# A change to a kernel

A Trainium2 kernel in raw Bass. Each change is traced through the code before it is run; then its result is given, and at the end why.

## The inputs

From the reference program:

~~~python
kernel_name = 'mk_flamingo_gated_d2_seqx_r8_4fc3f5'
~~~

The reference program's inputs, by name, type and shape:

~~~text
x: float32 [16, 128, 128]
ctx_1024: float32 [16, 120, 128]
g_xattn: float32 [2]
g_ffn: float32 [2]
L0_xattn_Wq: float32 [128, 128]
L0_xattn_bq: float32 [128]
L0_xattn_Wk: float32 [128, 128]
L0_xattn_bk: float32 [128]
L0_xattn_Wv: float32 [128, 128]
L0_xattn_bv: float32 [128]
L0_xattn_Wo: float32 [128, 128]
L0_xattn_bo: float32 [128]
L0_ffn_norm_scale: float32 [128]
L0_ffn_wg: float32 [128, 16]
L0_ffn_bg: float32 [16]
L0_ffn_w1: float32 [16, 128, 256]
L0_ffn_b1: float32 [16, 256]
L0_ffn_w2: float32 [16, 128, 128]
L0_ffn_b2: float32 [16, 128]
L1_xattn_Wq: float32 [128, 128]
L1_xattn_bq: float32 [128]
L1_xattn_Wk: float32 [128, 128]
L1_xattn_bk: float32 [128]
L1_xattn_Wv: float32 [128, 128]
L1_xattn_bv: float32 [128]
L1_ffn_W_exp: float32 [128, 512]
L1_ffn_b_exp: float32 [512]
L1_ffn_up_weights: float32 [9, 256, 2, 2]
L1_ffn_up_bias: float32 [512]
L1_ffn_down_weights: float32 [9, 256, 2, 2]
L1_ffn_W_con: float32 [512, 128]
L1_ffn_b_con: float32 [128]
L1_ffn_down_bias: float32 [128]
~~~

## The kernel

This version passes the check below. Parts that the changes do not touch are left out, as marked.

~~~python
from contextlib import ExitStack
import numpy as np
import concourse.bass as bass
from concourse import mybir
F32 = mybir.dt.float32
F32R = mybir.dt.float32r
ALU = mybir.AluOpType
ACT = mybir.ActivationFunctionType
AX = mybir.AxisListType
P = 128
GB = 4
LIMIT = 7.0
ALPHA = 1.702
EPS = 1e-5
GELU_LIMIT = float(LIMIT / (1.0 + np.exp(-ALPHA * LIMIT)))
class Own:
    def __init__(self, eng, sem):
        self.eng, self.sem, self.n, self.base = eng, sem, 0, 0
    def then_wait(self, ins):
        ins.then_inc(self.sem, 1)
        self.n += 1
        self.eng.wait_ge(self.sem, self.base + self.n)
    def mark(self, ins):
        ins.then_inc(self.sem, 1)
        self.n += 1
    def wait(self):
        self.eng.wait_ge(self.sem, self.base + self.n)
def flamingo_layers(nc, a, out):
    NT, NB, D = a["x"].shape
    M = a["ctx_1024"].shape[2]
    E = a["L0_ffn_wg"].shape[1]
    HD = 8
    H = D // HD
    HG = 4
    HR = H // HG
    G = NB // GB
    GT = GB * NT
    HID = a["L1_ffn_W_exp"].shape[1]
    STAGES = a["flies"].shape[0] // 2
# ... lines 40 to 45 stand in the diff
    with ExitStack() as ctx:
        def sb(name, shape, dt=F32):
            return ctx.enter_context(nc.sbuf_tensor(name, shape, dt))
        def sem(name):
            return ctx.enter_context(nc.semaphore(name))
        x_sb = sb("x_sb", [P, NB, D])
        xr = sb("xr", [P, NB, D])
        v_all = sb("v_all", [M, NB, 2 * D])
        v1_all = v_all[:, :, D:2 * D]
# ... lines 55 to 59 left out
        stats = sb("stats", [P, NB, 6])
        mean = sb("mean", [P, NB])
        rr = sb("rr", [P, 2, NB])
        rstd, rms = rr[:, 0, :], rr[:, 1, :]
        warm = sb("warm", [P, 2])
        rings = sb("rings", [P, 7, 2, GT])
        ident = sb("ident", [P, P])
# ... lines 67 to 72 left out
        rows = sb("rows", [P, 5 * D + 4 + E])
# ... lines 74 to 81 left out
        tg = sb("tg", [P, 4])
# ... lines 83 to 86 left out
        xn = sb("xn", [P, GB, D])
        xnt = sb("xnt", [P, GT])
        kt_row = sb("kt_row", [P, G, GB * M])
        qt_row = sb("qt_row", [P, 2, GT])
# ... lines 91 to 130 left out
        cs = sb("cs", [P, 5, 2, NB])
        minus_half = sb("minus_half", [P, 1])
        bw = sb("bw", [P, 2, 2 * HID])
# ... lines 134 to 136 left out
        ubs = sb("ubs", [HC, 3, P])
        ubx = sb("ubx", [P, 3, HC])
        ubw = sb("ubw", [HC, (STAGES - 2) * 2 * P])
# ... lines 140 to 146 stand in the diff
        OF = (2, 3, 0, 1)
        def score_bank(b, n):
            return bank[(HG * b + n) % 3]
        def turned_bank(b, gg):
            return bank[3 + (HG * b + gg) % 3]
        names = """ld_x0 ld_x1 ld_x2 ld_x3 ld_wa ld_wb ld_kb ld_small ld_w2 ld_moe ld_ffn ld_ub ctx_ld0 ctx_ld1 ctx_ld2 ctx_ld3 id_rdy consts qs_zero which_rdy ks_fill pick_rdy
            tanh_rdy xr_rdy xn_rdy xn_turned bvb_rdy bo_mm v1_rdy xnt_rdy
            k0_mm kt_rdy k1_mm k1_rdy v_mm v_rdy q_mm qt_rdy ks_ld0 ks_ld1 qs_ld0 qs_ld1
            s_mm nt_rdy nt_turned mxr_rdy mx_ld0 mx_ld1 bo_rdy st_mm exp_rdy v_st pv_mm ot_rdy ot_turned on_rdy on_turned ont_rdy o_mm x1_rdy
# ... lines 156 to 164 stand in the diff
        def pipelined(eng, body):
            for g in range(G):
                body(g)
        def first(g):
            return isinstance(g, int) and g == 0
        def last(g):
            return isinstance(g, int) and g == G - 1
        def high(g):
            return xhl[:, :, :].rearrange("p s c -> p (s c)")[:, bass.ds((g % 2) * 2 * GT, GT)]
        def low(g):
            return xhl[:, :, :].rearrange("p s c -> p (s c)")[:, bass.ds((g % 2) * 2 * GT + GT, GT)]
        block = ctx.enter_context(nc.Block())
        @block.sync
        def _(sp):
# ... lines 179 to 181 left out
            sp.dma_start(wt[:, 0:4, :], a["weights"][:, 0:4, :]).then_inc(s["ld_wa"], 16)
            rows_in(0)
            sp.dma_start(wt[:, 4:NW, :], a["weights"][:, 4:NW, :]).then_inc(s["ld_wb"], 16)
# ... lines 185 to 189 left out
            sp.dma_start(ubs[:, 0, :], a["L1_ffn_b_exp"]).then_inc(s["ld_ub"], 16)
            sp.dma_start(ubw[:, :], a["flies_chunks"]).then_inc(s["ld_ub"], 16)
# ... lines 192 to 204 left out
            sp.wait_ge(s["ks_fill"], 1)
            sp.wait_ge(s["kt_rdy"], 1)
            stack_k(0)
            sp.dma_start(wdn[:, :, :].rearrange("p c d -> p (c d)"), a["L1_ffn_W_con"]).then_inc(s["ld_ffn"], 16)
            sp.dma_start(bfly[:, 0, :], a["L1_ffn_W_exp"]).then_inc(s["ld_ffn"], 16)
            sp.dma_start(wg_sb[:, :], a["L0_ffn_wg"]).then_inc(s["ld_moe"], 16)
            sp.dma_start(b2_sb[:, :], a["L0_ffn_b2"]).then_inc(s["ld_moe"], 16)
            sp.wait_ge(s["qs_zero"], 1)
            sp.wait_ge(s["qt_rdy"], 1)
            stack_q(0)
            sp.wait_ge(s["kt_rdy"], 2)
            stack_k(1)
            sp.wait_ge(s["qt_rdy"], 2)
            stack_q(1)
            def stack_max(b):
                sp.wait_ge(s["mxr_rdy"], b + 1)
                sp.dma_start(qs[HD:P:32, (b // GB) % 2, :, b % GB * P:(b % GB + 1) * P], mxr[:, b % 2, :]
                             ).then_inc(s[f"mx_ld{b % 2}"], 16)
            for b in range(NB):
                stack_max(b)
                g = b // GB + 1
                if b == 2:
                    sp.wait_ge(s["xr_rdy"], G)
                    sp.dma_start(w2_sb[:, :, :], a["L0_ffn_w2"]).then_inc(s["ld_w2"], 16)
                if b % GB == 0 and 2 <= g < G:
                    sp.wait_ge(s["kt_rdy"], g + 1)
                    sp.wait_ge(s["st_mm"], (g - 1) * GB * HG)
                    stack_k(g)
# ... lines 233 to 243 stand in the diff
            own.mark(pool.memset(minus_half[:, :], -0.5))
            own.then_wait(pool.memset(ident[:, :], 0.0))
            pool.affine_select(out=ident[:, :], in_=ident[:, :], compare_op=ALU.not_equal, fill=1.0,
                               base=0, pattern=[[-1, P]], channel_multiplier=1).then_inc(s["id_rdy"], 1)
            own.mark(pool.memset(vst[:, :, :, :], 0.0))
            pool.memset(qs[:, :, :, :], 0.0).then_inc(s["qs_zero"], 1)
            own.wait()
# ... lines 251 to 255 left out
            def fetch(n):
                if n < NQ:
                    src = a["L0_ffn_w1"][:, 4 * n:4 * n + 4, :, :]
                    dst = bw[:, n % 2, :].rearrange("p (e t c) -> p e t c", e=4, t=2)
                elif n < NQ + 2 * STAGES:
                    v = a["flies"]
                    src = bass.AP(tensor=v.tensor, offset=v.offset + (n - NQ) * 2 * HID, ap=[[0, P], [1, 2 * HID]])
                    dst = bw[:, n % 2, :]
                else:
                    return
# ... lines 266 to 275 stand in the diff
                v = t[:, 0:width]
                return bass.AP(tensor=v.tensor, offset=v.offset + S,
                               ap=[v.ap[0], [2 * S, width // (2 * S)], [-S, 2], [1, S]])
# ... lines 279 to 282 left out
            def straight(dst, w, src):
                own.mark(pool.tensor_tensor(dst, w, src, ALU.mult))
            def crossed(dst, w, src, S, width):
                own.mark(pool.tensor_tensor(paired(dst, width, S), paired(w, width, S), swapped(src, width, S), ALU.mult))
            def summed(dst, a_, b_):
                own.wait()
                own.then_wait(pool.tensor_tensor(dst, a_, b_, ALU.add))
            inverse_root(1, GB, False)
            pool.wait_ge(s["ld_kb"], 16)
            pool.tensor_copy(bvb[:, :], bcol[:, CV0:CV0 + 1].to_broadcast([P, P])).then_inc(s["bvb_rdy"], 1)
# ... lines 293 to 295 left out
            pool.tensor_scalar(b1c[:, :], b1_in[:, 1, :], 1.0, None, ALU.add).then_inc(s["b1_rdy"], 1)
            for q in range(NQ):
# ... lines 298 to 301 left out
                ins = pool.tensor_tensor(lo, src, hi.bitcast(F32), ALU.subtract)
                ins.then_inc(s["w1_split"], 1)
# ... lines 304 to 306 left out
            for g in range(G):
                rows_ = slice(g * GB, (g + 1) * GB)
                pool.tensor_tensor(xr[:, rows_, :], x_sb[:, rows_, :],
                                   bcast[:, BO, :].unsqueeze(1).to_broadcast([P, GB, D]), ALU.add).then_inc(s["xr_rdy"], 1)
# ... lines 311 to 326 left out
                pool.tensor_tensor(upb[:, :], ubx[:, 0, :], up_bias, ALU.add).then_inc(s["upb_rdy"], 1)
            def values1(g):
                seqs = slice(g * GB, (g + 1) * GB)
                pool.wait_ge(s["v_rdy"], 2 * G)
                pool.tensor_tensor(v1_all[:, seqs, :], v1_all[:, seqs, :],
                                   bcast[0:M, BV1, :].unsqueeze(1).to_broadcast([M, GB, D]), ALU.add).then_inc(s["v1_rdy"], 1)
            pool.wait_ge(s["ld_ffn"], 16 * 2)
            def stage(k, op):
                n = NQ + k
                w, down = bw[:, n % 2, :], k >= STAGES
                S = 2 ** (2 * STAGES - 1 - k if down else k)
                if k == STAGES:
                    src = wdn[:, :, :].rearrange("p c d -> p (c d)")
                else:
                    src = bfly[:, (k - STAGES if down else k) % 2, :]
                dst = wup[:, :] if k == STAGES - 1 else bfly[:, ((k - STAGES if down else k) + 1) % 2, :]
                if op == 0:
                    fetched(n)
                    straight(bft[:, :], w[:, 0:HID], src)
                if op == 1:
                    crossed(bfx[:, :], w[:, HID:2 * HID], src, S, HID)
                if op == 2:
                    summed(dst, bft[:, :], bfx[:, :])
                    fetch(n + 2)
            for k in range(2 * STAGES - LATE):
                for op in range(3):
                    stage(k, op)
                if k == STAGES:
                    inverse_root(3, HALF, True)
            def remainders(g):
                pool.wait_ge(s["m_xh"], g + 1)
                pool.tensor_tensor(low(g), xnt[:, :], high(g).bitcast(F32), ALU.subtract).then_inc(s["m_xl"], 1)
            def product(g, e):
                n = g * E + e + 1
                pool.wait_ge(s["m_eq"], n)
# ... lines 362 to 389 stand in the diff
                act.dma_start(ctx_t[:, g, :].rearrange("p (b m) -> p b m", b=GB),
                              a["ctx_1024"][:, g * GB:(g + 1) * GB, :]).then_inc(s[f"ctx_ld{g}"], 16)
            context_in(0)
# ... lines 393 to 396 left out
            act.activation(warm[:, 0:1], minus_half[:, :], ACT.Exp)
            def keys(g):
                act.wait_ge(s["k0_mm"], g + 1)
                act.activation(kt_row[:, g, :], bank[4][:, 0:GB * M], ACT.Identity,
                               bias=bcol[:, CK0:CK0 + 1]).then_inc(s["kt_rdy"], 1)
                act.wait_ge(s["k1_mm"], g + 1)
                act.activation(k1_all[:, g * GB * M:(g + 1) * GB * M], bank[5][:, 0:GB * M], ACT.Identity,
                               bias=bcol[:, CK1:CK1 + 1]).then_inc(s["k1_rdy"], 1)
            def both_values(g):
                for half in range(2):
                    b = g * GB + 2 * half
                    act.wait_ge(s["v_mm"], 2 * g + half + 1)
                    act.activation(v_all[:, b:b + 2, :], bank[6 + half][0:M, :].rearrange("p (u d) -> p u d", u=2),
                                   ACT.Copy).then_inc(s["v_rdy"], 1)
            def rows_t(g):
# ... lines 412 to 414 left out
                act.activation(xnt[:, :], bank[3][:, :], ACT.Copy).then_inc(s["xnt_rdy"], 1)
            def queries(g):
                act.wait_ge(s["q_mm"], g + 1)
                act.activation(q_rows[g], bank[2][:, :], ACT.Identity,
                               bias=bcol[:, CQ0:CQ0 + 1]).then_inc(s["qt_rdy"], 1)
# ... lines 420 to 505 left out
            def attn1_xt(g):
                act.wait_ge(s["c_turned"], g + 1)
                act.activation(xct, TP[:, :], ACT.Copy).then_inc(s["c_xnt"], 1)
            def attn1_qt(g):
                act.wait_ge(s["c_q"], g + 1)
                act.activation(qt, TP[:, :], ACT.Identity, bias=bcol[:, CQ1:CQ1 + 1]).then_inc(s["c_qt"], 1)
# ... lines 512 to 516 left out
            def attn1_pt(g):
                act.wait_ge(s["c_p_turned"], g + 1)
                act.activation(p1t, TP[0:M, :], ACT.Copy).then_inc(s["c_pt"], 1)
            def turned_down():
                act.wait_ge(s["wd_turned"], 1)
                act.activation(wdn[:, :, :], TP[:, :].rearrange("p (c d) -> p c d", c=HC), ACT.Copy).then_inc(s["wd_rdy"], 1)
            def mixed(g):
                act.wait_ge(s["m_y"], g * E + E)
                act.activation(ys, SB[0][:, :], ACT.Copy).then_inc(s["m_ys"], 1)
            def mixture(g):
                for e in range(E):
                    n = g * E + e + 1
                    act.wait_ge(s["m_ha"], n)
                    need(act, "m_eq", n - 2)
                    act.activation(esg[:, e % 2, :], SB[1 + e % 2][:, :], ACT.Gelu_apprx_sigmoid,
                                   bias=b1_in[:, 0, e:e + 1]).then_inc(s["m_sg"], 1)
                    act.wait_ge(s["m_hb"], n)
                    need(act, "m_ec", n - 2)
                    act.activation(eb[:, e % 2, :], (SB[3], PK)[e % 2][:, :], ACT.Identity,
                                   bias=b1c[:, e:e + 1]).then_inc(s["m_eb"], 1)
                    if e == LAG - 1 and not first(g):
                        mixed(g - 1)
# ... lines 539 to 545 stand in the diff
                    if e == CQ_AT and not first(g):
                        attn1_qt(g - 1)
                    if e == EXP_AT and not last(g):
                        router_exp(g + 1)
                    if e == EXP_AT and not first(g):
                        attn1_exp(g - 1)
                    if e == CP_AT and not first(g):
# ... lines 553 to 582 stand in the diff
            def keys(g):
                pe.wait_ge(s[f"ctx_ld{g}"], 16)
                if g >= 1:
# ... lines 586 to 590 left out
            def both_values(g):
                for half in range(2):
                    if g >= 1:
                        pe.wait_ge(s["v_rdy"], 2 * g - 1 + half)
                    for u in (2 * half, 2 * half + 1):
                        mm = pe.matmul(bank[6 + half][0:M, (u % 2) * 2 * D:(u % 2 + 1) * 2 * D],
                                       ctx_t[:, g, u * M:(u + 1) * M],
                                       wt[:, WV0:WV0 + 2, :].rearrange("p i c -> p (i c)"), start=True, stop=True)
                    mm.then_inc(s["v_mm"], 1)
            def turn_rows0(g):
# ... lines 601 to 603 left out
                for u in range(GB):
                    mm = pe.transpose(bank[3][:, u * P:(u + 1) * P], xn_all[:, g * GB + u, :], ident[:, :])
                mm.then_inc(s["xn_turned"], 1)
            def queries(g):
# ... lines 608 to 610 left out
                pe.matmul(bank[2][:, :], wt[:, WQ0, :], xnt[:, :], start=True, stop=True).then_inc(s["q_mm"], 1)
# ... lines 612 to 627 left out
            def phase(b, half):
# ... lines 629 to 639 left out
                for r in range(HR):
                    for j in range(2):
                        if 0 <= b < NB:
                            gg = 2 * half + j
                            mm = pe.matmul(turned_bank(b, gg)[0:M, r * P:(r + 1) * P], ks[32 * gg:32 * gg + 32, i, r, mc],
# ... lines 645 to 647 left out
                        if ahead < NB:
                            n = 2 * half + j
                            rows32 = slice(32 * OF[n], 32 * OF[n] + 32)
                            mm = pe.matmul(score_bank(ahead, n)[:, r * M:(r + 1) * M], qs[rows32, ia, r, ta],
# ... lines 652 to 658 left out
            def values(b):
# ... lines 660 to 662 left out
                for half in range(2):
                    for odd in range(2):
                        for j in range(4):
                            h = half * 8 + 2 * j + odd
                            mm = pe.matmul(PO[32 * j:32 * j + 32, half * P:(half + 1) * P], vst[:, b % 2, h, :],
                                           prob[b % 2][:, h % HG, (h // HG) * P:(h // HG + 1) * P],
                                           start=(odd == 0), stop=(odd == 1))
                mm.then_inc(s["pv_mm"], 1)
            def turn_heads(b):
                pe.wait_ge(s["ot_rdy"], b + 1)
                for half in range(2):
                    mm = pe.transpose(PO[:, half * P:(1 + half) * P], ot[:, half * P:(half + 1) * P], ident[:, :])
                mm.then_inc(s["ot_turned"], 1)
            def turn_attn(b):
# ... lines 677 to 679 left out
                pe.transpose(TP[:, 0:P], on[:, :, :].rearrange("p h d -> p (h d)"), ident[:, :]).then_inc(s["on_turned"], 1)
            def project(b):
                pe.wait_ge(s["ont_rdy"], b + 1)
                pe.matmul(TP[:, 0:P], ont[:, :], wt[:, WO0, :], start=True, stop=True).then_inc(s["o_mm"], 1)
            def turn_normed(g):
# ... lines 685 to 688 left out
                for u in range(GB):
                    mm = pe.transpose((SB[0] if first(g) else TP)[:, u * P:(u + 1) * P], xn[:, u, :], ident[:, :])
                mm.then_inc(s["m_turned"], 1)
            def logits(g):
                pe.wait_ge(s["m_xnt"], g + 1)
                for u in range(GB):
                    mm = pe.matmul((SB[0] if first(g) else TP)[:, u * E:(u + 1) * E], xnt[:, u * P:(u + 1) * P], wg_sb[:, :],
                                   start=True, stop=True)
                mm.then_inc(s["m_lg_mm"], 1)
# ... lines 698 to 705 stand in the diff
            phase(-2, 0)
            queries(2)
            both_values(3)
# ... lines 709 to 751 left out
            def up(g, e):
                n = g * E + e + 1
                for branch, bk, read, done in ((0, HA[e % 2], "m_sg", "m_ha"), (1, HB_[e % 2], "m_eb", "m_hb")):
# ... lines 755 to 757 left out
                    pe.matmul(bk[:, :], w1_hi[:, e, branch, :], high(g), start=False, stop=True).then_inc(s[done], 1)
            def gate(g, e):
                need(pe, "m_eq", g * E + e - 1)
                pe.matmul(GBK[e % 2][:, :], pick_e[:, e, :], gt[:, :], start=True, stop=True).then_inc(s["m_gb"], 1)
            def down(g, e):
                if e == 0:
                    need(pe, "m_ys", g)
                    pe.matmul(Y[:, :], b2_sb[:, :], gt[:, :].bitcast(F32), start=True, stop=False,
                              skip_group_check=True)
                pe.wait_ge(s["m_s"], g * E + e + 1)
                pe.matmul(Y[:, :], w2_sb[:, e, :], es[e % len(es)], start=False, stop=(e == E - 1),
# ... lines 769 to 780 stand in the diff
            def attn1_turn(g):
                pe.wait_ge(s["c_xn"], g + 1)
                pe.wait_ge(s["m_x2"], g + 1)
                pe.wait_ge(s["m_lgd"], min(g + 3, G) if isinstance(g, int) else g + 3)
                for u in range(GB):
                    mm = pe.transpose(TP[:, u * P:(u + 1) * P], xc[:, u, :], ident[:, :])
                mm.then_inc(s["c_turned"], 1)
            def attn1_q(g):
                pe.wait_ge(s["c_xnt"], g + 1)
                pe.matmul(TP[:, :], wt[:, WQ1, :], xct, start=True, stop=True).then_inc(s["c_q"], 1)
            def attn1_scores(g):
                pe.wait_ge(s["c_qt"], g + 1)
                for u in range(GB):
                    mm = pe.matmul(TP[:, u * M:(u + 1) * M], qt[:, u * P:(u + 1) * P],
                                   k1_all[:, bass.ds((g * GB + u) * M, M)], start=True, stop=True)
                mm.then_inc(s["c_s"], 1)
            def attn1_p(g):
                pe.wait_ge(s["c_exp"], (g + 1) * GB)
                for u in range(GB):
                    mm = pe.transpose(TP[0:M, u * P:(u + 1) * P], p1[:, u, :], ident[:, :])
                mm.then_inc(s["c_p_turned"], 1)
            def attn1_values(g):
                pe.wait_ge(s["c_pt"], g + 1)
                pe.wait_ge(s["v1_rdy"], g + 1)
                for u in range(GB):
                    mm = pe.matmul(TP[:, u * P:(u + 1) * P], p1t[:, u * P:(u + 1) * P],
                                   v1_all[:, bass.ds(g * GB + u, 1), :], start=True, stop=True)
                mm.then_inc(s["c_pv"], 1)
            def mixture(g):
# ... lines 810 to 812 left out
                for e in range(E):
# ... lines 814 to 819 left out
                    if not first(g) or e >= 2:
                        up(g, e)
                    if e == 0:
                        pe.wait_ge(s["m_gt"], g + 1)
                    gate(g, e)
                    if e == LAG and not first(g):
                        turn_mixed(g - 1)
                    if e == XT_AT and not last(g):
# ... lines 828 to 834 stand in the diff
                    if e == CQ_AT and not first(g):
                        attn1_q(g - 1)
                    if e == CS_AT and not first(g):
                        attn1_scores(g - 1)
                    if e == CP_AT and not first(g):
                        attn1_p(g - 1)
                    if e == CV_AT and not first(g):
# ... lines 842 to 899 stand in the diff
            dve.wait_ge(s["id_rdy"], 1)
            own.then_wait(dve.tensor_reduce(which[:, :], ident[:, :].rearrange("p (g c) -> p c g", c=32), AX.X, ALU.add))
# ... lines 902 to 925 stand in the diff
                own.then_wait(dve.tensor_tensor(rstd_, root, sq, ALU.mult))
            def normed_rows(g):
                for u in range(GB):
                    b = g * GB + u
                    ins = dve.tensor_scalar(xn_all[:, b, :], x_sb[:, b, :], mean[:, b:b + 1], rstd[:, b:b + 1],
                                            ALU.subtract, ALU.mult)
                ins.then_inc(s["xn_rdy"], 1)
# ... lines 933 to 937 left out
            own.wait()
# ... lines 939 to 943 left out
            own.wait()
# ... lines 945 to 948 left out
            def row_bias():
                dve.wait_ge(s["ld_small"], 16)
                dve.wait_ge(s["tanh_rdy"], 1)
                own.then_wait(dve.tensor_scalar(bcast[:, BO, :], bcast[:, BO, :], tg[:, 0:1], None, ALU.mult))
                dve.wait_ge(s["bo_mm"], 1)
                dve.scalar_tensor_tensor(bcast[:, BO, :], bank[5][:, 0:P], tg[:, 0:1], bcast[:, BO, :],
                                         ALU.mult, ALU.add).then_inc(s["bo_rdy"], 1)
            def maxima(b, n):
                dve.wait_ge(s["s_mm"], b * HG + n + 1)
# ... lines 958 to 972 left out
            def norm_rows(g):
                for u in range(GB):
                    b = bass.ds(g * GB + u, 1)
                    ins = dve.tensor_scalar(xn[:, u, :], xr[:, b, :].rearrange("p o d -> p (o d)"),
# ... lines 977 to 987 left out
                dve.tensor_tensor(gw[:, 0, :, :], lg[:, :, :], best, ALU.subtract).then_inc(s["m_lgd"], 1)
# ... lines 989 to 1057 left out
            def rows_again(g):
                for u in range(GB):
                    b = bass.ds(g * GB + u, 1)
                    own.mark(dve.tensor_scalar(xo[:, u, :], xr[:, b, :].rearrange("p o d -> p (o d)"),
                                               mean[:, b], rstd[:, b], ALU.subtract, ALU.mult))
            def residual2(g):
# ... lines 1064 to 1067 left out
                rows = xr[:, bass.ts(g, GB), :]
# ... lines 1069 to 1076 left out
            def attn1_variances(g):
# ... lines 1078 to 1082 left out
                own.wait()
                variances(GB, cst, cmean[:, :])
            def attn1_norm(g, k):
                refined(k + 4, GB, crstd[:, :].unsqueeze(1))
                for u in range(GB):
                    b = bass.ds(g * GB + u, 1)
                    ins = dve.tensor_scalar(xc[:, u, :], xr[:, b, :].rearrange("p o d -> p (o d)"),
                                            cmean[:, u:u + 1], crstd[:, u:u + 1], ALU.subtract, ALU.mult)
                ins.then_inc(s["c_xn"], 1)
# ... lines 1092 to 1099 left out
            def attn1_residual(g):
                own.wait()
                dve.wait_ge(s["c_pv"], g + 1)
                for u in range(GB):
                    row = xr[:, bass.ds(g * GB + u, 1), :].rearrange("p o d -> p (o d)")
                    ins = dve.scalar_tensor_tensor(row, TP[:, u * P:(u + 1) * P], rs1[:, 1, u:u + 1], row,
                                                   ALU.mult, ALU.add)
                ins.then_inc(s["c_x3"], 1)
            def attn1_stats(g):
                dve.wait_ge(s["c_x3"], g + 1)
                dve.tensor_copy(gs[:, 3, 1:2], tg[:, 0:1])
                for u in range(GB):
# ... lines 1112 to 1117 stand in the diff
                    dve.wait_ge(s["m_sg"], n)
                    dve.wait_ge(s["m_gb"], n)
                    need(dve, "m_s", n - 2)
                    dve.scalar_tensor_tensor(eq[:, j, :], esg[:, j, :], GELU_LIMIT, (PQ, PO)[j][:, :],
                                             ALU.min, ALU.mult).then_inc(s["m_eq"], 1)
                    dve.wait_ge(s["m_eb"], n)
                    dve.tensor_scalar(ec[:, j, :], eb[:, j, :], LIMIT + 1.0, 1.0 - LIMIT, ALU.min, ALU.max
                                      ).then_inc(s["m_ec"], 1)
                    if not first(g):
                        if e == LAG - 1:
# ... lines 1128 to 1130 left out
                        if e == LAG + 1:
                            attn1_variances(g - 1)
                        if e == LAG + 3:
                            attn1_norm(g - 1, g)
                        if e == CS_AT:
                            attn1_maxima(g - 1)
                        if e == CP_AT:
                            attn1_sums(g - 1)
                        if e == CV_AT:
# ... lines 1140 to 1145 stand in the diff
                        if e == LAG:
                            norm_rows(g + 1)
                        if e == LG_AT:
                            router_top(g + 1)
                        if e == LG_AT + 1:
                            router_ties(g + 1)
                        if e == LG_AT + 4:
                            router_chosen(g + 1)
                        if e == LG_AT + 5:
                            router_gates(g + 1)
# ... lines 1156 to 1207 stand in the diff
    n = w.shape[1] * 2
    rows = []
    for k, m in enumerate(w):
        v = m.reshape(n // (2 << k), 1 << k, 2, 2)
        one, two = (v[..., 1, 0], v[..., 0, 1]) if transposed else (v[..., 0, 1], v[..., 1, 0])
        rows.append([np.stack([v[..., 0, 0], v[..., 1, 1]], axis=1).reshape(n),
                     np.stack([one, two], axis=1).reshape(n)])
    return np.array(rows)
def laid_out(v):
    up = coefficients(v["L1_ffn_up_weights"], False)
    down = coefficients(v["L1_ffn_down_weights"], True)
# ... lines 1219 to 1257 left out
~~~

## The check

Each version is built for the chip and then run in the instruction-level simulator with its race detector on. The run must end, and the outputs must be finite and agree with the reference within bounds. A version can fail by a data race, a semaphore race, a deadlock, NaN or inf, wrong values, a read of memory that it has not written, or a refusal by the build. The simulator fills memory that was never written with NaN and refuses most reads of bytes that still belong to an earlier tile.

## Change 1, to the kernel above

~~~diff
--- before.py
+++ after.py
@@ -40,6 +40,7 @@
     HC = HID // P
     LAG, XT_AT, LG_AT, CX_AT, CQ_AT, CS_AT, EXP_AT, CP_AT, CV_AT, GT_AT = 3, 6, 7, 8, 9, 10, 11, 12, 13, 15
     LATE = 4
+    NORM4 = 8
     HALF = NB // 2
     SCALE = HD ** -0.5
     assert NT == P and D == P and H == HG * HR
@@ -140,7 +141,11 @@
         wup = sb("wup", [P, HID])
         wdn = sb("wdn", [P, HC, D])
         upb = sb("upb", [P, HC])
-        gh = x_sb[:, :, :].rearrange("p (c b) d -> p c (b d)", c=HC)
+        kt_flat = kt_row[:, :, :].rearrange("p g t -> p (g t)")
+        xns = (xn, rings[:, 0, 1, :].rearrange("p (b d) -> p b d", b=GB))
+        xnts = (xnt[:, :], rings[:, 0, 0, :])
+        hid = ([bw[:, c // 2, c % 2 * GT:(c % 2 + 1) * GT] for c in range(HC)],
+               [qt_row[:, 0, :], qt_row[:, 1, :], kt_flat[:, 0:GT], kt_flat[:, GT:2 * GT]])
         bcd = sb("bcd", [P, D])
         bank = [ctx.enter_context(nc.psum_tensor(f"bank{i}", [P, 512], F32)) for i in range(8)]
         SB, PK, PQ, TP, PO = bank[0:4], bank[4], bank[5], bank[6], bank[7]
@@ -156,9 +161,10 @@
             w1_split b1_rdy
             m_xn m_turned m_xnt m_xh m_xl m_lg_mm m_lgd m_exp m_ghl m_g_turned m_gt m_ha m_hb m_gb m_sg m_eb m_eq
             m_ec m_s m_y m_ys m_ys_turned m_x2 c_xn c_turned c_xnt c_q c_qt c_s c_max c_exp c_p_turned c_pt c_pv c_x3
-            ln2_var ln2_pow d_xn d_turned d_xnt d_h d_g d_o d_x4 d_out dve_own pool_own bw_ld0 bw_ld1
+            ln2_var ln2_pow d_xn d_bias d_turned d_xnt d_h d_g d_o d_x4 d_out dve_own pool_own bw_ld0 bw_ld1
             bf_rdy wd_turned wd_rdy us_rdy ub_turned ub_rdy upb_rdy""".split()
         s = {n: sem(n) for n in names}
+        CH = (SB[1], SB[3], PQ, SB[2], PO)
         def need(eng, name, value):
             if not isinstance(value, int) or value > 0:
                 eng.wait_ge(s[name], value)
@@ -233,11 +239,11 @@
                 if b % GB == 1 and 2 <= g < G:
                     sp.wait_ge(s["qt_rdy"], g + 1)
                     stack_q(g)
-            for g in range(G):
+            for g in range(G + 1):
+                seqs = slice(g * GB, (g + 1) * GB) if g < G - 1 else slice((g + G - 1) * 2, (g + G) * 2)
                 sp.wait_ge(s["d_x4"], g + 1)
-                sp.dma_start(out[:, g * GB:(g + 1) * GB, :],
-                             xr[:, g * GB:(g + 1) * GB, :]).then_inc(s["d_out"], 16)
-            sp.wait_ge(s["d_out"], 16 * G)
+                sp.dma_start(out[:, seqs, :], xr[:, seqs, :]).then_inc(s["d_out"], 16)
+            sp.wait_ge(s["d_out"], 16 * (G + 1))
         @block.gpsimd
         def _(pool):
             own = Own(pool, s["pool_own"])
@@ -266,10 +272,10 @@
                 pool.dma_start(dst, src).then_inc(s[f"bw_ld{n % 2}"], 16)
             def fetched(n):
                 pool.wait_ge(s[f"bw_ld{n % 2}"], 16 * (n // 2 + 1))
-            def inverse_root(k, n, both):
+            def inverse_root(k, n, both, at=0):
                 pool.wait_ge(s["ln2_var"], k)
                 j = 2 if both else 1
-                pool.tensor_tensor(cs[:, 1, 0:j, 0:n], cs[:, 0, 0:j, 0:n],
+                pool.tensor_tensor(cs[:, 1, 0:j, at:at + n], cs[:, 0, 0:j, at:at + n],
                                    minus_half[:, 0:1].unsqueeze(2).to_broadcast([P, j, n]), ALU.pow
                                    ).then_inc(s["ln2_pow"], 1)
             def swapped(t, width, S):
@@ -362,28 +368,40 @@
                 pool.wait_ge(s["m_ec"], n)
                 need(pool, "m_y", n - len(es))
                 pool.tensor_tensor(es[e % len(es)], eq[:, e % 2, :], ec[:, e % 2, :], ALU.mult).then_inc(s["m_s"], 1)
+            def with_biases(g):
+                pool.wait_ge(s["d_xn"], g + 1)
+                rows_ = xr[:, g * GB:(g + 1) * GB, :]
+                pool.tensor_tensor(rows_, rows_, bcd[:, :].unsqueeze(1).to_broadcast([P, GB, D]), ALU.add
+                                   ).then_inc(s["d_bias"], 1)
             def mixture(g):
                 for e in range(E):
                     product(g, e)
-                    if first(g) and e < 3 * LATE:
-                        stage(2 * STAGES - LATE + e // 3, e % 3)
-                    if first(g) and e == 3 * LATE:
+                    if g < G - 1 and e % HG == 1:
+                        i = g * HG + e // HG
+                        stage(2 * STAGES - LATE + i // 3, i % 3)
+                    if g == G - 2 and e == E - 2:
                         pool.tensor_copy(bft[0:1, 0:1], bfly[0:1, STAGES % 2, 0:1]).then_inc(s["bf_rdy"], 1)
                         pool.wait_ge(s["bf_rdy"], 1)
                         up_bias_stages()
-                    if first(g) and e >= 3 * LATE:
-                        values1(e - 3 * LATE)
+                    if first(g) and e >= E - G:
+                        values1(e - E + G)
                     if e == E - 2 and first(g):
                         inverse_root(4, HALF, True)
                     if e == LAG + 2 and not first(g):
                         inverse_root(g + 4, GB, False)
                     if e == XT_AT and not last(g):
                         remainders(g + 1)
+                    if e == NORM4 + 1 and last(g):
+                        inverse_root(G + 4, 2 * GB, False)
+                    if e >= E - 2 and last(g):
+                        with_biases(e - E + 2)
             remainders(0)
             pipelined(pool, mixture)
-            inverse_root(G + 4, 3 * GB, False)
-            inverse_root(G + 5, GB, False)
+            inverse_root(G + 5, GB, False, GB)
             inverse_root(G + 6, GB, False)
+            with_biases(2)
+            inverse_root(G + 7, GB, False)
+            with_biases(3)
         @block.scalar
         def _(act):
             def context_in(g):
@@ -539,7 +557,7 @@
                     if e == XT_AT and not last(g):
                         normed_t(g + 1)
                         high_t(g + 1)
-                    if e == E - 2 and first(g):
+                    if e == 1 and last(g):
                         turned_down()
                     if e == CX_AT and not first(g):
                         attn1_xt(g - 1)
@@ -553,30 +571,41 @@
                         attn1_pt(g - 1)
                     if e == E - 1 and not last(g):
                         gates_t(g + 1)
-            pipelined(act, mixture)
-            mixed(G - 1)
             def hidden_xt(g):
                 act.wait_ge(s["d_turned"], g + 1)
-                act.activation(xnt[:, :], PK[:, :], ACT.Copy).then_inc(s["d_xnt"], 1)
-            def hidden(g):
-                if g >= 1:
-                    act.wait_ge(s["d_o"], g)
-                for c in range(HC):
-                    act.wait_ge(s["d_h"], g * HC + c + 1)
-                    act.activation(gh[:, c, :], SB[c][:, :], ACT.Gelu, bias=upb[:, c:c + 1]).then_inc(s["d_g"], 1)
+                act.activation(xnts[g % 2], (TP if g == 0 else PK)[:, :], ACT.Copy).then_inc(s["d_xnt"], 1)
+            def hidden(g, c):
+                need(act, "d_o", g - 1)
+                act.wait_ge(s["d_h"], g * HC + c + 1)
+                act.activation(hid[g % 2][c], CH[(g * HC + c) % 5][:, :], ACT.Gelu, bias=upb[:, c:c + 1]).then_inc(s["d_g"], 1)
+            def hidden_half(c, i):
+                g, t = G - 1, slice(i * GT // 2, (i + 1) * GT // 2)
+                act.wait_ge(s["d_o"], g - 1)
+                act.wait_ge(s["d_h"], (g + i) * HC + c + 1)
+                act.activation(hid[g % 2][c][:, t], CH[(g * HC + c) % 5][:, t], ACT.Gelu, bias=upb[:, c:c + 1]).then_inc(s["d_g"], 1)
+            pipelined(act, mixture)
             hidden_xt(0)
+            act.wait_ge(s["upb_rdy"], 1)
+            hidden(0, 0)
+            hidden(0, 1)
+            mixed(G - 1)
+            hidden(0, 2)
+            hidden_xt(1)
+            hidden(0, 3)
+            for c in range(HC):
+                hidden(1, c)
             attn1_xt(G - 1)
-            act.wait_ge(s["upb_rdy"], 1)
-            hidden(0)
+            hidden_xt(2)
             attn1_qt(G - 1)
-            hidden_xt(1)
+            act.activation(warm[:, 0:1], minus_half[:, :], ACT.Exp)
             attn1_exp(G - 1)
             attn1_pt(G - 1)
-            hidden(1)
-            hidden_xt(2)
-            hidden(2)
+            for c in range(HC):
+                hidden(2, c)
             hidden_xt(3)
-            hidden(3)
+            for i in range(2):
+                for c in range(HC):
+                    hidden_half(c, i)
         @block.tensor
         def _(pe):
             pe.wait_ge(s["id_rdy"], 1)
@@ -698,8 +727,6 @@
             def turn_gates(g):
                 pe.wait_ge(s["m_ghl"], g + 1)
                 need(pe, "c_x3", g - 1)
-                if g == 1:
-                    pe.wait_ge(s["wd_rdy"], 1)
                 for u in range(GB):
                     mm = pe.transpose((SB[0] if first(g) else TP)[0:2 * E, u * P:(u + 1) * P], ghl[:, u, :], ident[:, :])
                 mm.then_inc(s["m_g_turned"], 1)
@@ -769,12 +796,26 @@
                           skip_group_check=True).then_inc(s["m_y"], 1)
             def turn_mixed(g):
                 pe.wait_ge(s["m_ys"], g + 1)
+                if g == G - 2:
+                    pe.wait_ge(s["wd_rdy"], 1)
+                if last(g):
+                    pe.wait_ge(s["d_xnt"], 1)
                 for u in range(GB):
                     mm = pe.transpose(TP[:, u * P:(u + 1) * P], ys[:, u * P:(u + 1) * P], ident[:, :])
                 mm.then_inc(s["m_ys_turned"], 1)
+            def turn_rows(g):
+                pe.wait_ge(s["d_xn"], g + 1)
+                if g == 0:
+                    pe.wait_ge(s["c_x3"], G - 1)
+                if g >= 2:
+                    pe.wait_ge(s["d_xnt"], g)
+                for u in range(GB):
+                    mm = pe.transpose((TP if g == 0 else PK)[:, u * P:(u + 1) * P], xns[g % 2][:, u, :], ident[:, :])
+                mm.then_inc(s["d_turned"], 1)
             def turn_down():
                 pe.wait_ge(s["bf_rdy"], 1)
-                pe.wait_ge(s["m_lgd"], 2)
+                pe.wait_ge(s["m_gt"], G)
+                pe.wait_ge(s["c_x3"], G - 2)
                 for c in range(HC):
                     mm = pe.transpose(TP[:, c * P:(c + 1) * P], bfly[:, STAGES % 2, c * P:(c + 1) * P], ident[:, :])
                 mm.then_inc(s["wd_turned"], 1)
@@ -828,7 +869,7 @@
                         turn_normed(g + 1)
                     if e == LG_AT and not last(g):
                         logits(g + 1)
-                    if e == E - 2 and first(g):
+                    if e == 1 and last(g):
                         turn_down()
                     if e == CX_AT and not first(g):
                         attn1_turn(g - 1)
@@ -842,58 +883,72 @@
                         attn1_values(g - 1)
                     if e == GT_AT and not last(g):
                         turn_gates(g + 1)
+                    if e == E - 1 and last(g):
+                        turn_rows(0)
                     if e >= LAG:
                         down(g, e - LAG)
                     elif not first(g):
                         down(g - 1, E - LAG + e)
             pipelined(pe, mixture)
-            for e in range(E - LAG, E):
-                down(G - 1, e)
-            pe.wait_ge(s["c_x3"], G - 1)
+            def hidden_in(g, c):
+                pe.wait_ge(s["d_xnt"], g + 1)
+                need(pe, "d_g", g * HC + c - 4)
+                pe.matmul(CH[(g * HC + c) % 5][:, :], wup[:, c * P:(c + 1) * P], xnts[g % 2], start=True,
+                          stop=True).then_inc(s["d_h"], 1)
+            def hidden_half(c, i):
+                g, t = G - 1, slice(i * GT // 2, (i + 1) * GT // 2)
+                pe.wait_ge(s["d_xnt"], g + 1)
+                need(pe, "d_g", g * HC + c - 4)
+                pe.matmul(CH[(g * HC + c) % 5][:, t], wup[:, c * P:(c + 1) * P], xnts[g % 2][:, t], start=True,
+                          stop=True).then_inc(s["d_h"], 1)
+            def hidden_out(g, us):
+                pe.wait_ge(s["d_g"], (g + 1) * HC + (HC if g == G - 1 and 3 in us else 0))
+                if us[0] == 0:
+                    need(pe, "d_x4", g)
+                for u in us:
+                    for c in range(HC):
+                        mm = pe.matmul(SB[0][:, u * P:(u + 1) * P], hid[g % 2][c][:, u * P:(u + 1) * P], wdn[:, c, :],
+                                       start=(c == 0), stop=(c == HC - 1))
+                if 3 in us or g == G - 1:
+                    mm.then_inc(s["d_o"], 1)
+            every = range(GB)
+            pe.wait_ge(s["m_sg"], G * E - 1)
+            hidden_in(0, 0)
+            down(G - 1, E - 3)
+            pe.wait_ge(s["m_eb"], G * E - 1)
+            hidden_in(0, 1)
+            down(G - 1, E - 2)
+            pe.wait_ge(s["m_eq"], G * E - 1)
+            hidden_in(0, 2)
+            down(G - 1, E - 1)
+            pe.wait_ge(s["m_sg"], G * E)
+            hidden_in(0, 3)
+            pe.wait_ge(s["m_eb"], G * E)
+            turn_rows(1)
             turn_mixed(G - 1)
             pe.wait_ge(s["m_eq"], G * E)
-            def turn_rows(g):
-                pe.wait_ge(s["d_xn"], g + 1)
-                if g >= 1:
-                    pe.wait_ge(s["d_xnt"], g)
-                for u in range(GB):
-                    mm = pe.transpose(PK[:, u * P:(u + 1) * P], xn[:, u, :], ident[:, :])
-                mm.then_inc(s["d_turned"], 1)
-            def hidden_in(g):
-                pe.wait_ge(s["d_xnt"], g + 1)
+            for c in range(HC):
+                hidden_in(1, c)
+            pe.wait_ge(s["wd_rdy"], 1)
+            hidden_out(0, every)
+            attn1_turn(G - 1)
+            turn_rows(2)
+            attn1_q(G - 1)
+            hidden_out(1, every[:1])
+            attn1_scores(G - 1)
+            hidden_out(1, every[1:])
+            attn1_p(G - 1)
+            hidden_in(2, 0)
+            attn1_values(G - 1)
+            for c in range(1, HC):
+                hidden_in(2, c)
+            hidden_out(2, every)
+            turn_rows(3)
+            for i in range(2):
                 for c in range(HC):
-                    if g >= 1:
-                        pe.wait_ge(s["d_g"], (g - 1) * HC + c + 1)
-                    pe.matmul(SB[c][:, :], wup[:, c * P:(c + 1) * P], xnt[:, :], start=True,
-                              stop=True).then_inc(s["d_h"], 1)
-            def hidden_out(g):
-                pe.wait_ge(s["d_g"], (g + 1) * HC)
-                if g >= 1:
-                    pe.wait_ge(s["d_x4"], g)
-                else:
-                    pe.wait_ge(s["wd_rdy"], 1)
-                for u in range(GB):
-                    for c in range(HC):
-                        mm = pe.matmul(PO[:, u * P:(u + 1) * P], gh[:, c, u * P:(u + 1) * P], wdn[:, c, :],
-                                       start=(c == 0), stop=(c == HC - 1))
-                mm.then_inc(s["d_o"], 1)
-            turn_rows(0)
-            hidden_in(0)
-            attn1_turn(G - 1)
-            attn1_q(G - 1)
-            turn_rows(1)
-            attn1_scores(G - 1)
-            hidden_in(1)
-            attn1_p(G - 1)
-            attn1_values(G - 1)
-            hidden_out(0)
-            turn_rows(2)
-            hidden_in(2)
-            hidden_out(1)
-            turn_rows(3)
-            hidden_in(3)
-            hidden_out(2)
-            hidden_out(3)
+                    hidden_half(c, i)
+            hidden_out(3, every[:2])
+            hidden_out(3, every[2:])
         @block.vector
         def _(dve):
             own = Own(dve, s["dve_own"])
@@ -902,24 +957,25 @@
             dve.tensor_tensor(which2[:, :], which[0:32, 0:E], which[0:32, E:2 * E], ALU.add).then_inc(s["which_rdy"], 1)
             own.then_wait(dve.tensor_copy(ks[:, 0, :, :], which[:, HD:HD + 1].unsqueeze(2).to_broadcast([P, HR, GB * M])))
             dve.tensor_copy(ks[:, 1, :, :], ks[:, 0, :, :]).then_inc(s["ks_fill"], 1)
-            def variances(n, stat, mean_, both=False):
+            def variances(n, stat, mean_, both=False, at=0):
+                c = slice(at, at + n)
                 own.mark(dve.tensor_tensor(mean_, stat[:, :, 1], stat[:, :, 4], ALU.add))
-                own.mark(dve.tensor_tensor(cs[:, 2, 0, 0:n], stat[:, :, 1], stat[:, :, 4], ALU.subtract))
-                own.mark(dve.tensor_tensor(cs[:, 3, 0, 0:n], stat[:, :, 2], stat[:, :, 5], ALU.add))
+                own.mark(dve.tensor_tensor(cs[:, 2, 0, c], stat[:, :, 1], stat[:, :, 4], ALU.subtract))
+                own.mark(dve.tensor_tensor(cs[:, 3, 0, c], stat[:, :, 2], stat[:, :, 5], ALU.add))
                 own.wait()
                 own.mark(dve.tensor_scalar(mean_, mean_, 0.5, None, ALU.mult))
-                own.mark(dve.tensor_tensor(cs[:, 2, 0, 0:n], cs[:, 2, 0, 0:n], cs[:, 2, 0, 0:n], ALU.mult))
-                own.mark(dve.tensor_scalar(cs[:, 3, 0, 0:n], cs[:, 3, 0, 0:n], 1.0 / D, EPS, ALU.mult, ALU.add))
+                own.mark(dve.tensor_tensor(cs[:, 2, 0, c], cs[:, 2, 0, c], cs[:, 2, 0, c], ALU.mult))
+                own.mark(dve.tensor_scalar(cs[:, 3, 0, c], cs[:, 3, 0, c], 1.0 / D, EPS, ALU.mult, ALU.add))
                 own.wait()
-                ins = dve.scalar_tensor_tensor(cs[:, 0, 0, 0:n], cs[:, 2, 0, 0:n], 0.25, cs[:, 3, 0, 0:n],
+                ins = dve.scalar_tensor_tensor(cs[:, 0, 0, c], cs[:, 2, 0, c], 0.25, cs[:, 3, 0, c],
                                                ALU.mult, ALU.add)
                 if both:
                     own.then_wait(ins)
-                    ins = dve.tensor_scalar(cs[:, 0, 1, 0:n], cs[:, 0, 0, 0:n], 1.0 + EPS, -EPS, ALU.mult, ALU.add)
+                    ins = dve.tensor_scalar(cs[:, 0, 1, c], cs[:, 0, 0, c], 1.0 + EPS, -EPS, ALU.mult, ALU.add)
                 ins.then_inc(s["ln2_var"], 1)
-            def refined(k, n, rstd_, j=1):
+            def refined(k, n, rstd_, j=1, at=0):
                 dve.wait_ge(s["ln2_pow"], k)
-                root, sq, v = cs[:, 1, 0:j, 0:n], cs[:, 4, 0:j, 0:n], cs[:, 0, 0:j, 0:n]
+                root, sq, v = (cs[:, i, 0:j, at:at + n] for i in (1, 4, 0))
                 own.then_wait(dve.tensor_tensor(sq, root, root, ALU.mult))
                 own.then_wait(dve.tensor_tensor(sq, sq, v, ALU.mult))
                 own.then_wait(dve.tensor_scalar(sq, sq, -0.5, 1.5, ALU.mult, ALU.add))
@@ -1112,6 +1168,20 @@
                     b = bass.ds(g * GB + u, 1)
                     own.mark(dve.bn_stats(stats[:, b, :].rearrange("p o s -> p (o s)"),
                                           xr[:, b, :].rearrange("p o d -> p (o d)")))
+            def normed(g):
+                own.wait()
+                need(dve, "d_turned", g - 1)
+                for u in range(GB):
+                    b = g * GB + u
+                    ins = dve.tensor_scalar(xns[g % 2][:, u, :], xr[:, b, :], mean[:, b:b + 1], rstd[:, b:b + 1],
+                                            ALU.subtract, ALU.mult)
+                ins.then_inc(s["d_xn"], 1)
+            def residual4(g, us):
+                rows = xr[:, g * GB + us[0]:g * GB + us[-1] + 1, :]
+                dve.wait_ge(s["d_bias"], g + 1)
+                dve.wait_ge(s["d_o"], g + 1 + (1 if g == G - 1 and 3 in us else 0))
+                dve.scalar_tensor_tensor(rows, SB[0][:, us[0] * P:(us[-1] + 1) * P].rearrange("p (b d) -> p b d", b=len(us)),
+                                         tg[:, 3:4], rows, ALU.mult, ALU.add).then_inc(s["d_x4"], 1)
             def mixture(g):
                 for e in range(E):
                     j, n = e % 2, g * E + e + 1
@@ -1140,6 +1210,17 @@
                             attn1_residual(g - 1)
                         if e == E - 1:
                             attn1_stats(g - 1)
+                    if last(g):
+                        if e == NORM4:
+                            own.wait()
+                            variances(2 * GB, stats[:, 0:2 * GB, :], mean[:, 0:2 * GB])
+                        if e == NORM4 + 3:
+                            refined(G + 4, 2 * GB, rr[:, 0:1, 0:2 * GB])
+                            normed(0)
+                        if e == NORM4 + 4:
+                            normed(1)
+                        if e == NORM4 + 6:
+                            rows_again(g)
                     if e == 1 and g == 1:
                         refined(4, HALF, rr[:, :, HALF:NB], 2)
                     if not last(g):
@@ -1156,52 +1237,27 @@
             mixture(0)
             for g in range(1, G):
                 mixture(g)
-            def normed(g):
-                own.wait()
-                if g >= 1:
-                    dve.wait_ge(s["d_turned"], g)
-                for u in range(GB):
-                    b = g * GB + u
-                    ins = dve.tensor_scalar(xn[:, u, :], xr[:, b, :], mean[:, b:b + 1], rstd[:, b:b + 1],
-                                            ALU.subtract, ALU.mult)
-                ins.then_inc(s["d_xn"], 1)
-            def with_biases(g):
-                dve.wait_ge(s["d_xn"], g + 1)
-                rows = xr[:, g * GB:(g + 1) * GB, :]
-                own.mark(dve.tensor_tensor(rows, rows, bcd[:, :].unsqueeze(1).to_broadcast([P, GB, D]), ALU.add))
-            def residual4(g):
-                rows = xr[:, g * GB:(g + 1) * GB, :]
-                own.wait()
-                dve.wait_ge(s["d_o"], g + 1)
-                dve.scalar_tensor_tensor(rows, PO[:, :].rearrange("p (b d) -> p b d", b=GB), tg[:, 3:4], rows,
-                                         ALU.mult, ALU.add).then_inc(s["d_x4"], 1)
-            done = 3 * GB
-            rows_again(G - 1)
+            two, three, every = 2 * GB, 3 * GB, range(GB)
             own.wait()
-            variances(done, stats[:, 0:done, :], mean[:, 0:done])
-            refined(G + 4, done, rr[:, 0:1, 0:done])
-            normed(0)
+            variances(GB, stats[:, two:three, :], mean[:, two:three], at=GB)
             residual2(G - 1)
             attn1_variances(G - 1)
-            attn1_norm(G - 1, G + 1)
-            normed(1)
-            with_biases(0)
+            refined(G + 5, GB, rr[:, 0:1, two:three], at=GB)
+            attn1_norm(G - 1, G + 2)
+            normed(2)
+            residual4(0, every)
             attn1_maxima(G - 1)
-            with_biases(1)
             attn1_sums(G - 1)
+            residual4(1, every)
             attn1_residual(G - 1)
-            residual4(0)
-            normed(2)
             attn1_stats(G - 1)
             own.wait()
-            variances(GB, stats[:, done:NB, :], mean[:, done:NB])
-            refined(G + 6, GB, rr[:, 0:1, done:NB])
+            variances(GB, stats[:, three:NB, :], mean[:, three:NB])
+            refined(G + 7, GB, rr[:, 0:1, three:NB])
             normed(3)
-            with_biases(2)
-            with_biases(3)
-            residual4(1)
-            residual4(2)
-            residual4(3)
+            residual4(2, every)
+            residual4(3, every[:2])
+            residual4(3, every[2:])
 def by_row_groups(v):
     return v.reshape((4, 4, 8) + v.shape[1:]).swapaxes(0, 1).swapaxes(1, 2).reshape(v.shape)
 def coefficients(w, transposed):
~~~

### Trace

1. The diff, hunk by hunk.
- `NORM4 = 8` is added.
- `gh` is removed; `xns`, `xnts`, `hid` alias `xn`, `xnt`, `rings[:, 0]`, `bw`, `qt_row`, `kt_row`.
- Semaphore `d_bias`; bank ring `CH` = banks 1, 3, 5, 2, 7.
- Sync: G+1 stores.
- `inverse_root`, `variances`, `refined` get a column offset `at` into `cs`.
- Pool: late stages spread over g < G-1, `bf_rdy` moves to g = G-2, `with_biases` moves here.
- Scalar: `turned_down` moves to last g; new tail.
- Tensor: `wd_rdy` wait moves to `turn_mixed`; `turn_rows(0)` uses TP; `hidden_out` writes SB[0]; half matmuls.
- Vector: `normed(0)`, `normed(1)`, `rows_again` move into last g; `residual4` reads SB[0].

2. Sizes. `ld_x0..3` and `both_values(3)` give G = 4, NB = 16, GT = 512, HC = 4. `values1(e - 3 * LATE)` for four groups gave E = 16. Stores: slices 0:4, 4:8, 8:12, then g = 3 gives 12:14, g = 4 gives 14:16. `d_x4` gets five increments, `d_out` 80. Stages: i = 0..11 over g = 0..2, the last sum at g = 2, e = 13, before `bf_rdy` at e = 14. These counts agree.

3. `ln2_var` / `ln2_pow`. In g = 3: `attn1_variances(2)` at e = 4 is 7, NORM4 is 8, then the tail gives 9 (`at=GB`), 10, 11. Pool waits 7, 8, 9 (`GB` offset), 10, 11. `refined(9, at=GB)` uses columns 4:8, `attn1_norm(3, 6)` waits 10 on columns 0:4. Does variance 9 overwrite columns still read by pow 8? `refined(8)` waited `ln2_pow >= 8` and ended in `then_wait`. Each variance from 10 on follows a wait for the previous pow on its columns.

4. `with_biases` on Pool writes `xr` after `d_xn >= g+1`, so after the reads of `normed`; `residual4` waits `d_bias`. This tensor_tensor add in SBUF is legal on GpSimd. The writer of `bcd` is left out.

5. TP (bank 6) in g = 3. `turn_down` at e = 1 waits `m_gt >= 4` and `c_x3 >= 2`, the last two readers. `turn_mixed(2)` waits `wd_rdy`. `turn_rows(0)` waits `c_x3 >= 3`. `turn_mixed(3)` waits `d_xnt >= 1`. `attn1_turn(3)` waits `m_x2 >= 4`. Each write named here follows its reader by a direct wait.

6. CH against the mixture. `hidden_in(0,0)` to bank 1 after `m_sg >= 63` (e = 14 reads SB[1]); bank 3 after `m_eb >= 63`; bank 5 after `m_eq >= 63`; bank 2 after `m_sg >= 64`; PK after `m_eb >= 64`; bank 7, index 4, after `m_eq >= 64`. Index k ≥ 5 needs `d_g >= k-4`, the reader of index k-5. All five banks are covered for whole matmuls.

7. SB[0]. `hidden_out(0)` waits `d_g >= 4`; Scalar issued `mixed(3)` before `hidden(0, 2)`, and `turn_mixed(3)` waited `m_ys >= 4` earlier on Tensor. `hidden_out(g)` waits `d_x4 >= g`. Each u closes its group over c before the next start, so clearing the bank's bits loses no sum.

8. `xns`, `xnts`, `hid`. `normed(0)` writes `xn` at e = 11; its last reader `turn_normed(3)` lies in g = 2, behind the router chain. `hidden_xt(2)` writes `xnt` after `d_turned >= 3`; `turn_rows(2)` comes after `hidden_out(0)`, which waited `d_g >= 4`. `hidden_xt(3)` follows `hidden_out(2)` likewise. `hidden` waits `d_o >= g-1` before reusing `hid`. `bw` was last read at g = 2 on Pool, and `upb_rdy` follows. Whether `ys`, `es`, `xct`, `qt` or `xo` alias `rings[:, 0]`, `qt_row` or `kt_row` is defined in lines left out.

9. The halves of g = 3 on CH. Indices 12..15 are banks 5, 2, 7, 1. For i = 1 Tensor writes columns 256:512 of the bank whose columns 0:256 Scalar reads for i = 0. Waits: `need(pe, "d_g", g * HC + c - 4)` gives 8, 9, 10, 11 for both halves. `hidden_out(2)` already waited `d_g >= 12`, so all eight matmuls issue freely. Scalar's read of bank 5 half 0 starts at `d_h >= 13` and raises `d_g` to 13 when done. The fifth matmul, bank 5 half 1, follows three other matmuls and waits only for 8. Nothing places it after `d_g >= 13`. The Trainium skill, "PSUM — Partial Sum Buffer", states that two engines on one bank and quadrant collide even at disjoint columns, and that guarding goes by bank, not address. All 128 partitions are used. The same holds for banks 2, 7 and 1.

10. The halves on SB[0]. `hidden_out(3, every[:2])` waits `d_g >= 16`, `d_x4 >= 3`, writes columns 0:256, raises `d_o` to 4. `residual4(3, every[:2])` waits `d_o >= 4` and reads those columns on Vector. `hidden_out(3, every[2:])` waits `d_g >= 20` only, since `us[0] == 0` is false, and writes columns 256:512 of bank 0. No `d_x4 >= 4` wait separates that write from the Vector read: a second unordered pair in one bank.

11. Deadlock. Tensor in g = 3, e = 15 needs `d_xn >= 1` (Vector e = 11) and `c_x3 >= 3` (e = 13), both needing only earlier Tensor work. Pool's `with_biases(0)`, `(1)` need Vector e = 11, 12. Vector's `refined(8)` at e = 11 needs Pool at e = 9, which needs `m_ec` 58. `turn_down` needs Pool g = 2, e = 14, whose `up_bias_stages` is mostly left out. Tail: `residual2(3)` needs `turn_mixed(3)`, which needs `mixed(3)`, `turn_rows(1)`; both reachable. `residual4(0)` needs `d_bias >= 1`, `d_o >= 1`, given before `attn1_turn(3)`. `with_biases(2)` follows pow 10 and waits `normed(2)`; pow 11 needs variance 11, independent of it. `residual4(1)` needs `d_o >= 2` from `hidden_out(1, every[1:])`, issued after `attn1_scores`, waiting `d_g >= 8`, already met. No printed cycle.

12. Weighing. Counts, offsets and byte-level orders hold on the printed lines. Steps 9 and 10 leave a Tensor write unordered against a Scalar or Vector read of the same bank, on every schedule, with disjoint bytes. The first met is bank 5 in `hidden_half`. The byte ranges do not overlap, so a check going by address alone would let the version through, and the Trainium skill does not say how the detector tracks PSUM. By the bank rule the forecast is a PSUM bank conflict.

Verdict before the run: it fails with a data race (chance of passing: 42 in 100).

### Result

The version failed with a data race.

~~~text
PsumBankConflict: PSUM bank conflict (core 0): Activation READ(bank5) and the earlier PE WRITE(bank5) both use PSUM bank 5, partitions 0-31, and nothing orders them: the earlier instruction is PE instruction #1627 and engine Activation is only synchronized with PE instructions through #1623.
Prior Instruction I-3881 :  PE Matmult wait:S[d_g]>=8 out=[dt.float32@bank5_set+256:[[512, 128], [1, 256]]] in=[dt.float32@rings_set+256:[[7168, 128], [1, 256]], dt.float32@wup_set:[[512, 128], [1, 128]]] start_tensor_calc=True stop_tensor_calc=True tile_size=(128, 128) tile_position=(0, 0)  update:S[d_h]++1
Current Instruction I-1561 : ACT Activation wait:S[d_h]>=13 out=[dt.float32@qt_row_set:[[1024, 128], [1, 256]]] in=[dt.float32@bank5_set:[[512, 128], [1, 256]], dt.float32@upb_set:[[4, 128], [1, 1]], 1, 0] func=ActivationFunctionType.Gelu  update:S[d_g]++1
~~~

## Trying a fix

Step 9 found this: I-3881, the fifth half matmul, writes bank5 columns 256:512 after only `d_g`>=8, while I-1561, released by `d_h`>=13, reads columns 0:256. Step 10's `SB[0]` halves repeat the slip. The second halves need other banks, each ordered after its last reader.

~~~diff
--- before.py
+++ after.py
@@ -583,5 +583,5 @@
                 act.wait_ge(s["d_o"], g - 1)
                 act.wait_ge(s["d_h"], (g + i) * HC + c + 1)
-                act.activation(hid[g % 2][c][:, t], CH[(g * HC + c) % 5][:, t], ACT.Gelu, bias=upb[:, c:c + 1]).then_inc(s["d_g"], 1)
+                act.activation(hid[g % 2][c][:, t], CH[((g + i) * HC + c) % 5][:, t], ACT.Gelu, bias=upb[:, c:c + 1]).then_inc(s["d_g"], 1)
             pipelined(act, mixture)
             hidden_xt(0)
@@ -899,6 +899,6 @@
                 g, t = G - 1, slice(i * GT // 2, (i + 1) * GT // 2)
                 pe.wait_ge(s["d_xnt"], g + 1)
-                need(pe, "d_g", g * HC + c - 4)
-                pe.matmul(CH[(g * HC + c) % 5][:, t], wup[:, c * P:(c + 1) * P], xnts[g % 2][:, t], start=True,
+                need(pe, "d_g", (g + i) * HC + c - 4)
+                pe.matmul(CH[((g + i) * HC + c) % 5][:, t], wup[:, c * P:(c + 1) * P], xnts[g % 2][:, t], start=True,
                           stop=True).then_inc(s["d_h"], 1)
             def hidden_out(g, us):
@@ -908,5 +908,5 @@
                 for u in us:
                     for c in range(HC):
-                        mm = pe.matmul(SB[0][:, u * P:(u + 1) * P], hid[g % 2][c][:, u * P:(u + 1) * P], wdn[:, c, :],
+                        mm = pe.matmul((PK if g == G - 1 and us[0] > 0 else SB[0])[:, u * P:(u + 1) * P], hid[g % 2][c][:, u * P:(u + 1) * P], wdn[:, c, :],
                                        start=(c == 0), stop=(c == HC - 1))
                 if 3 in us or g == G - 1:
@@ -1181,5 +1181,6 @@
                 dve.wait_ge(s["d_bias"], g + 1)
                 dve.wait_ge(s["d_o"], g + 1 + (1 if g == G - 1 and 3 in us else 0))
-                dve.scalar_tensor_tensor(rows, SB[0][:, us[0] * P:(us[-1] + 1) * P].rearrange("p (b d) -> p b d", b=len(us)),
+                src = PK if g == G - 1 and us[0] > 0 else SB[0]
+                dve.scalar_tensor_tensor(rows, src[:, us[0] * P:(us[-1] + 1) * P].rearrange("p (b d) -> p b d", b=len(us)),
                                          tg[:, 3:4], rows, ALU.mult, ALU.add).then_inc(s["d_x4"], 1)
             def mixture(g):
~~~

Half indices 12..19 now continue the five-bank ring: index 16 takes bank 3, and index 17 returns to bank 5 after `d_g`>=13. `PK` is free once `d_xnt`>=4, which `hidden_half` waits for on Tensor. Counts stay 20 for `d_g` and 5 for `d_o`, and no wait cycle appears. The remaining risk is a later fault that this one hid, such as an alias of `rings` or `kt_row`; a pass is likelier. Chance of passing: 85 in 100.

The patched version passed the check.

The run confirms the build, the order and the values in the simulator; it was not run on a chip. The patch cures the fault: indices 17..19 now wait for `d_g` 13, 14 and 15, giving up the free issue of all eight half matmuls. No run tested the `PK` hunks alone. "The second halves need other banks" is too strong: a wait on the first half's reader would also do. No further place shows.

## Why change 1 failed

The deciding rule is in the Trainium skill, "PSUM — Partial Sum Buffer": two engines on one bank and quadrant collide even at disjoint columns. By that page the two collide on the chip when they overlap in time: status 1004 and mostly wrong reads.

Before the change `hidden_in` wrote each bank whole, from group 1 on after the `d_g` of its last read, and `hidden_out` waited for `d_x4` before it wrote `PO` again.

The trace in hindsight. The forecast before the run was right, and steps 9 and 10 decided it; both hold.

The doubt in step 12, whether the detector goes by address or by bank, is settled: its message goes by bank and partitions. The failing run stopped before the `SB[0]` pair of step 10, so that pair's failure was not seen; the patched version moves its second half to `PK`. Steps 4, 8 and 11 rested partly on left-out lines (the writer of `bcd`, the aliases of `rings[:, 0]`, `up_bias_stages`), as did "behind the router chain" in step 8. The patched version leaves those lines alone and passes the simulator.

To carry over. When a matmul output is split into column halves so that a reader can start early, check whether the second half's write lands in the PSUM bank that the reader of the first half is using. If it does, it must be ordered after that reader, for instance by a wait on that reader's semaphore, or go to another bank whose own last reader is already ordered before it, since disjoint columns do not separate two engines.
